# A change to a kernel

A Trainium2 kernel in raw Bass. Each change is traced through the code before it is run; then its result is given, and at the end why.

## The inputs

From the reference program:

~~~python
kernel_name = 'mk_adaln_d1_jaxref_r8_92ca05'
_drawn_inputs = setup_inputs
def setup_inputs(seed: int=0):
    np.random.seed(seed)
    _w = jnp.asarray
    def _L0_attn_setup():
        import jax, jax.numpy as jnp
        import numpy as np
        D_MODEL = 128
        NUM_HEADS = 16
        HEAD_DIM = D_MODEL // NUM_HEADS
        key = jax.random.key(seed)
        ks = jax.random.split(key, 5)
        B, S = (1, 512)
        scale = 0.02
        return {'x': jax.random.normal(ks[0], (B, S, D_MODEL), dtype=jnp.float32), 'w_q': jax.random.normal(ks[1], (D_MODEL, D_MODEL), dtype=jnp.float32) * scale, 'w_k': jax.random.normal(ks[2], (D_MODEL, D_MODEL), dtype=jnp.float32) * scale, 'w_v': jax.random.normal(ks[3], (D_MODEL, D_MODEL), dtype=jnp.float32) * scale, 'w_o': jax.random.normal(ks[4], (D_MODEL, D_MODEL), dtype=jnp.float32) * scale}
    _L0_attn_in = _L0_attn_setup()
    def _L0_ffn_setup():
        import jax, jax.numpy as jnp
        import numpy as np
        SL, BS, HS, FF, E, TOPK = (256, 2, 128, 512, 8, 2)
        key = jax.random.key(seed)
        ks = jax.random.split(key, 6)
        T = SL * BS
        x = jax.random.normal(ks[0], (SL, BS, HS), jnp.float32)
        scores = jax.random.uniform(ks[1], (T, E), jnp.float32)
        expert_weights = jax.random.uniform(ks[2], (T, TOPK), jnp.float32)
        expert_indices = jax.random.randint(ks[3], (T, TOPK), 0, E, jnp.int32)
        w1 = jax.random.normal(ks[4], (E, HS, FF), jnp.float32) * (1.0 / np.sqrt(HS))
        w2 = jax.random.normal(ks[5], (E, FF, HS), jnp.float32) * (1.0 / np.sqrt(FF))
        bias = jnp.zeros((HS,), jnp.float32)
        return dict(x=x, scores=scores, expert_weights=expert_weights, expert_indices=expert_indices, w1=w1, w2=w2, bias=bias)
    _L0_ffn_in = _L0_ffn_setup()
    _L0_c = _w((lambda *s: np.random.randn(*s).astype(np.float32) * 0.05)(2, 128))
    _L0_wmod = _w((lambda *s: np.random.randn(*s).astype(np.float32) * 0.05)(128, 6 * 128) * 128 ** (-0.5))
    _d = {'L0_attn_x': _L0_attn_in['x'], 'L0_attn_w_q': _L0_attn_in['w_q'], 'L0_attn_w_k': _L0_attn_in['w_k'], 'L0_attn_w_v': _L0_attn_in['w_v'], 'L0_attn_w_o': _L0_attn_in['w_o'], 'L0_ffn_scores': _L0_ffn_in['scores'], 'L0_ffn_expert_weights': _L0_ffn_in['expert_weights'], 'L0_ffn_expert_indices': _L0_ffn_in['expert_indices'], 'L0_ffn_w1': _L0_ffn_in['w1'], 'L0_ffn_w2': _L0_ffn_in['w2'], 'L0_ffn_bias': _L0_ffn_in['bias'], 'L0_c': _L0_c, 'L0_wmod': _L0_wmod}
    _x0 = _d['L0_attn_x']
    _d['L0_attn_x'] = jax.random.normal(jax.random.fold_in(jax.random.key(seed), 1), (2, 1024, 128), dtype=_x0.dtype)
    del _x0
    return _d
def setup_inputs(seed=0):
    import zlib
    import numpy as np
    out = dict(_drawn_inputs(seed))
    spreads = {'L0_ffn_bias': (0.0, 0.317)}
    factors = {'L0_attn_w_q': 8.0, 'L0_attn_w_k': 8.0, 'L0_attn_w_v': 8.0, 'L0_attn_w_o': 8.0}
    for name, (base, spread) in spreads.items():
        noise = np.random.default_rng([zlib.crc32(name.encode()), seed]).standard_normal(out[name].shape)
        drawn = base * np.exp(spread * noise) if base else spread * noise
        out[name] = jnp.asarray(drawn.astype(out[name].dtype))
    for name, factor in factors.items():
        out[name] = (out[name] * factor).astype(out[name].dtype)
    return out
~~~

## The kernel

This version passes the check below. Parts that the changes do not touch are left out, as marked.

~~~python
from contextlib import ExitStack
import concourse.bass as bass
from concourse import mybir
F32 = mybir.dt.float32
BF16 = mybir.dt.bfloat16
I32 = mybir.dt.int32
ALU = mybir.AluOpType
ACT = mybir.ActivationFunctionType
AX = mybir.AxisListType
P = 128
EPS = 1e-5
def adaln_block(nc, x, w_q, w_k, w_v, w_o, expert_weights, expert_indices, w1, w2, bias, c, wmod, out):
    B, S, D = x.shape
    H, HD = 16, 8
    assert D == P and H * HD == D
    T = B * S
    NT = T // P
    TB = S // P
    CH = 512
    NCH = T // CH
    CT = CH // P
    E, _, FF = w1.shape
    FT, TOPK = expert_indices.shape
    assert FT == CH
    FB = FF // P
    PARTS = 3
    TERMS = 6
    ROWS = TERMS * HD
    MROWS = 2
    HG = 64
    QH = 4
    G = B * H // QH
    HALVES = S // CH
    U = G * HALVES
    SLOTS = 4
    KT = S // P
    VC = HD + 1
    SCALE = float(HD) ** -0.5
    XB = KT * QH
    MT = QH * CT
    CHAIN = 11
    RSQRT_BITS = 0x5F3759DF
    WARM = 40
    PRING = 4
    ctx = ExitStack()
    with ctx:
        def sb(name, shape, dt=F32):
            return ctx.enter_context(nc.sbuf_tensor(name, shape, dt))
        def sem(name):
            return ctx.enter_context(nc.semaphore(name))
        q_rows = nc.dram_tensor("q_rows", [B * H, ROWS, S], BF16).ap()
        k_rows = nc.dram_tensor("k_rows", [B * H, ROWS, S], BF16).ap()
        gate_rows = nc.dram_tensor("gate_rows", [E, FT], F32).ap()
# ... lines 54 to 69 left out
        gbb_tok = sb("gbb_tok", [P, B, D])
        ident = sb("ident", [P, P])
        ident_b = sb("ident_b", [P, P], BF16)
        ones = sb("ones", [P, P])
        bn = sb("bn", [P, NT, 6])
        mv = sb("mv", [P, NT, 2])
        ve = sb("ve", [P, NT])
        sd = sb("sd", [P, NT])
        rs = sb("rs", [P, 4, NT])
        split = sb("split", [P, NCH, 2, PARTS, CH], BF16)
        resid = sb("resid", [P, 4, CH])
        v_all = sb("v_all", [P, G, KT, QH, VC])
        v_st = sb("v_st", [P, 2, KT, QH, VC])
        q_buf = [sb(f"q_buf{n}", [P, 2, CH], BF16) for n in range(SLOTS)]
        k_buf = [sb(f"k_buf{n}", [P, QH, S], BF16) for n in range(2)]
        negmax = sb("negmax", [P, 2, CT, 2])
        one_rows = sb("one_rows", [MROWS, 2, S], BF16)
        zero_rows = sb("zero_rows", [MROWS, 2, CH], BF16)
        zeros = sb("zeros", [P, CT, 2])
        mparts = sb("mparts", [P, 2, CT, 2, MROWS], BF16)
        mrow_sb = [sb(f"mrow_sb{n}", [2 * MROWS, CH], BF16) for n in range(2)]
        probs = sb("probs", [P, PRING, QH, CH])
        o_sb = sb("o_sb", [P, CH])
        o_rec = sb("o_rec", [P, CT, QH])
        heads = sb("heads", [P, B, HALVES, CT, D])
        heads_t = sb("heads_t", [P, NCH, CH])
        idx_i = sb("idx_i", [P, CT, TOPK], I32)
        idx_f = sb("idx_f", [P, CT, TOPK])
        ew = sb("ew", [P, CT, TOPK])
        hit = sb("hit", [P, E, CT, TOPK])
        gate = sb("gate", [P, CT, E])
        gate_t = sb("gate_t", [E, FT])
        gate_b = sb("gate_b", [P, E, FT])
        h2_t = sb("h2_t", [P, FT])
        w1_sb = [sb(f"w1_sb{n}", [P, FF]) for n in range(2)]
        w2_sb = [sb(f"w2_sb{n}", [P, FB, D]) for n in range(2)]
        act = sb("act", [P, 2, FT])
        acg = sb("acg", [P, 2, FT])
        y_t = sb("y_t", [P, FT])
        credit = sb("credit", [P, 3])
        res = x_sb
        ps = ctx.enter_context(nc.psum_tensor("ps", [P, 8, 512], F32))
        row_scores = [ps[:, 0:2, :], ps[:, 2:4, :]]
        acc = ps[:, 6, :]
        misc = ps[:, 7, :]
        names = ["c_in", "c_turned", "wts_in", "wo_in", "wmod_in", "small_in", "ident_made", "fills_made", "k_filled", "q_cleared", "v_ones", "ones_made", "ident_cleared", "part_low2",
                 "w_turned", "w_turned_sb", "silu", "silu_dve", "mod_mm", "mod_made", "gates_made", "wo_made", "wo_turned",
                 "wo_turned_sb", "stats", "var_ready", "sd_ready", "rstd", "xn_made", "xn_turned", "h_made",
                 "qk_mm", "v_mm", "part_high", "resid_made", "part_mid", "part_low", "v_made", "q_spilled",
                 "k_spilled", "v_staged", "gate_made", "gate_turned", "gate_t_sb", "gate_spilled", "gate_b_in",
                 "gbb_made", "gates_turned", "gbb_tok_made", "x_biased",
                 "row_mm", "max_done", "max_split", "m_turned", "m_copied", "m_rows_a", "m_rows_b",
                 "col_mm", "exp_done", "value_mm", "acc_copied", "o_turned", "o_rec_made", "o_made",
                 "hd_turned", "hd_sb", "proj_mm", "x1_made", "st2", "var2", "sd2", "rstd2", "xn2", "xn2_turned", "h2_made",
                 "w1_in0", "w1_in1", "w2_in0", "w2_in1", "ff1_mm", "gelu_done", "gated", "ff2_mm", "y_sb", "y_turned",
                 "y_added", "stored"]
        s = {n: sem(n) for n in names}
        x_in = [sem(f"x_in{n}") for n in range(NCH)]
        q_in = [sem(f"q_in{n}") for n in range(SLOTS)]
        spilled = [sem(f"spilled{n}") for n in range(8)]
        v_in = [sem(f"v_in{n}") for n in range(2)]
        k_in = [sem(f"k_in{n}") for n in range(2)]
        block = ctx.enter_context(nc.Block())
        x_rows = x.rearrange("b (t p) d -> p (b t) d", p=P)
        out_rows = out.rearrange("b (t p) d -> p (b t) d", p=P)
        q_write = q_rows.rearrange("(b h) (d t) n -> b (h d) t n", b=B, t=TERMS)
        k_write = k_rows.rearrange("(b h) (d t) n -> b (h d) t n", b=B, t=TERMS)
        STEPS = SLOTS * KT
        PROJ = [(0, 1, 4), (0, 0, 5), (1, 1, 0), (1, 0, 6), (2, 1, 5), (3, 1, 4), (2, 0, 5), (3, 0, 4)]
        NP0 = 4
        V_BANK = [7, 4, 6, 6]
        T_BANK = [2, 3, 6, 6]
        PIECES = {-22: ("proj", 4), -21: ("turn", 3), -20: ("proj", 5), -19: ("proj", 6), -16: ("proj", 7),
                  -15: ("value", 2), -14: ("value", 3), -13: ("clear", 0), -4: ("gates", 0), -3: ("gate rows", 0)}
        PREPARE = {-12: 0, -11: 1, -10: 2, -9: 3, -8: 4, -7: 5, -6: 6}
        TAIL = STEPS - LEAD_ROW + 1
        TAIL_PIECES = {TAIL: ("turn", 0), TAIL + 1: ("proj", 0), TAIL + 3: ("turn", 1), TAIL + 4: ("proj", 1),
                       TAIL + 5: ("norm", 0), TAIL + 7: ("turn", 2), TAIL + 8: ("proj", 2)}
        def col_bank(i, q, j):
            return (4, 5, 0, 1)[j] if in_tail(i, q) else 4 + j % 2
        def in_tail(i, q):
            return type(i) is int and i > 0 and q >= TAIL
        def tail_piece(i, q):
            return TAIL_PIECES.get(q, (None, 0)) if in_tail(i, q) else (None, 0)
        def stream(i, q, lead):
            n = q + lead
            unit = i * SLOTS + n // KT
            if n < 0 or (type(unit) is int and unit >= U):
                return None
            return unit, n // KT % SLOTS, n % KT
        def start_of(i, q, lead):
            found = stream(i, q, lead)
            return found if found is not None and found[2] == 0 else None
        def pipeline(eng, step):
            for q in range(-LEAD_ROW, 0):
                step(0, q)
            with eng.Fori(0, U // SLOTS - 1) as i:
                for q in range(STEPS):
                    step(i, q)
            for q in range(STEPS):
                step(U // SLOTS - 1, q)
        def spill(eng, n, ready):
            chunk, is_k, _ = PROJ[n]
            b, at = chunk // HALVES, (chunk % HALVES) * CH
            for at_term, k, part in ((0, 3, 0), (3, 2, 1), (5, 1, 2)) if is_k else ((5, 1, 0), (3, 2, 1), (0, 3, 2)):
                if ready[part]:
                    eng.wait_ge(*ready[part])
                if is_k:
                    src = split[:, chunk, 1, part:part + 1, :].to_broadcast([P, k, CH])
                else:
                    src = split[:, chunk, 0, 0:k, :]
                eng.dma_start((k_write if is_k else q_write)[b][:, at_term:at_term + k, at:at + CH], src).then_inc(spilled[n], 16)
        def load_q(eng, buf, g, half, first=False):
            for par in range(2):
                src = q_rows.rearrange("(g r two) w n -> g two w r n", r=2, two=2)[g, par][:, :, half * CH:(half + 1) * CH]
                eng.dma_start(q_buf[buf][HG * par:HG * par + ROWS, :, :], src).then_inc(q_in[buf], 16)
                if not first:
                    eng.dma_start(q_buf[buf][HG * par + ROWS:HG * par + ROWS + MROWS, :, :], zero_rows[:, :, :]).then_inc(q_in[buf], 16)
        def load_k(eng, buf, g):
            for par in range(2):
                src = k_rows.rearrange("(g r two) w n -> g two w r n", r=2, two=2)[g, par]
                eng.dma_start(k_buf[buf][HG * par:HG * par + ROWS, par::2, :], src).then_inc(k_in[buf], 16)
        def stage_values(eng, buf, g):
            eng.dma_start(v_st[:, buf, :, :, :], v_all[:, g, :, :, :]).then_inc(v_in[buf], 16)
        def send_max_rows(eng, v_next, buf, pair):
            eng.wait_ge(s["m_copied"], 2 * v_next - 1 + pair)
            for par in range(2):
                eng.dma_start(q_buf[buf][HG * par + ROWS:HG * par + ROWS + MROWS, pair, :],
                              mrow_sb[pair][MROWS * par:MROWS * par + MROWS, :]).then_inc(
                                  s["m_rows_b" if pair else "m_rows_a"], 16)
        @block.sync
        def _(sp):
# ... lines 202 to 234 left out
            def step(i, q):
                if type(i) is int and i > 0 and q == TAIL:
                    sp.wait_ge(s["gate_spilled"], 16)
                    sp.dma_start(gate_b[:, :, :], gate_rows.rearrange("(o e) t -> o e t", o=1).to_broadcast([P, E, FT])).then_inc(s["gate_b_in"], 16)
                    for n in range(2):
                        sp.dma_start(w1_sb[n][:, :], w1_v[:, n, :]).then_inc(s[f"w1_in{n}"], 16)
                        sp.dma_start(w2_sb[n][:, :, :], w2_v[:, n, :, :]).then_inc(s[f"w2_in{n}"], 16)
                if start_of(i, q, LEAD_MA):
                    u, t, _ = stream(i, q, LEAD_MA)
                    send_max_rows(sp, u + 1, t, 0)
                if start_of(i, q, LEAD_MB):
                    u, t, _ = stream(i, q, LEAD_MB)
                    send_max_rows(sp, u + 1, t, 1)
                if type(i) is int and q == -12:
                    for n in range(4, 8):
                        spill(sp, n, [(s["part_low2"], n - 3), None, None])
# ... lines 251 to 255 left out
                load = start_of(i, q, LEAD_LOAD)
                if load and not (type(load[0]) is int and load[0] < SLOTS):
                    u, t, _ = load
                    g = i * 2 + (q + LEAD_LOAD) // KT // 2
                    sp.wait_ge(s["col_mm"], (u - 3) * XB)
                    load_q(sp, t, g, t % 2)
                    if t % 2 == 0:
                        sp.wait_ge(s["col_mm"], (u - 2) * XB)
                        load_k(sp, t // 2, g)
                load = start_of(i, q, LEAD_LOAD_V)
                if load and load[1] % 2 == 0 and not (type(load[0]) is int and load[0] < SLOTS):
                    u, t, _ = load
                    sp.wait_ge(s["value_mm"], PRING + KT * (u - 2))
                    stage_values(sp, t // 2, i * 2 + (q + LEAD_LOAD_V) // KT // 2)
            pipeline(sp, step)
            for n in range(1, NCH):
# ... lines 272 to 283 left out
        def _(pool):
# ... lines 285 to 300 left out
            def low2(n):
                chunk, is_k, _ = PROJ[n]
                pool.wait_ge(s["part_mid"], n + 1)
                pool.tensor_tensor(split[:, chunk, is_k, 2, :], resid[:, n % 4, :], split[:, chunk, is_k, 1, :],
                                   ALU.subtract).then_inc(s["part_low2"], 1)
            def split_max(v_next, pair):
                pool.wait_ge(s["max_done"], 2 + MT * (v_next - 1) + (pair + 1) * MT // 2)
                pool.tensor_tensor(mparts[:, pair, :, :, 0], negmax[:, pair, :, :], zeros[:, :, :],
                                   ALU.add).then_inc(s["max_split"], 1)
                pool.wait_ge(s["max_split"], 4 * v_next - 3 + 2 * pair)
                pool.tensor_tensor(mparts[:, pair, :, :, 1], negmax[:, pair, :, :], mparts[:, pair, :, :, 0],
                                   ALU.subtract).then_inc(s["max_split"], 1)
            def step(i, q):
                if start_of(i, q, LEAD_MA):
                    split_max(stream(i, q, LEAD_MA)[0] + 1, 0)
                if start_of(i, q, LEAD_MB):
                    split_max(stream(i, q, LEAD_MB)[0] + 1, 1)
                piece, n = PIECES.get(q, (None, 0))
                if piece == "proj":
                    low2(n)
                if q == -1:
                    pool.wait_ge(s["gbb_tok_made"], 1)
                    pool.wait_ge(s["xn_made"], NT)
                    for n in range(CT, NT):
                        pool.tensor_tensor(x_sb[:, n, :], x_sb[:, n, :], gbb_tok[:, n // TB, :], ALU.add).then_inc(s["x_biased"], 1)
            pipeline(pool, step)
        @block.scalar
        def _(ac):
            ac.dma_start(c_sb[:, :], c).then_inc(s["c_in"], 16)
            for n, w in enumerate((w_q, w_k, w_v)):
                ac.dma_start(w_nat[:, n, :], w).then_inc(s["wts_in"], 16)
            ac.wait_ge(s["c_turned"], 1)
            ac.activation(c_t[:, 0, :], ps[:, 0, 384:384 + B], ACT.Exp, scale=-1.0).then_inc(s["silu"], 1)
            ac.wait_ge(s["w_turned"], 1)
            ac.activation(w_t[:, :, :], ps[:, 7, 0:384].rearrange("p (n d) -> p n d", n=3), ACT.Copy).then_inc(s["w_turned_sb"], 1)
            def modulate(n):
                b = n // HALVES
                ac.wait_ge(s["xn_turned"], n + 1)
                ac.activation(h_t[:, n * CH:(n + 1) * CH], ps[:, T_BANK[n], :], ACT.Identity,
                              bias=mod[:, 0, b:b + 1], scale=mod[:, 1, b:b + 1]).then_inc(s["h_made"], 1)
            def high(n):
                chunk, is_k, bank = PROJ[n]
                ac.wait_ge(s["qk_mm"], n + 1)
                ac.activation(split[:, chunk, is_k, 0, :], ps[:, bank, :], ACT.Copy).then_inc(s["part_high"], 1)
            def mid(n):
                chunk, is_k, _ = PROJ[n]
                ac.wait_ge(s["resid_made"], n + 1)
                ac.activation(split[:, chunk, is_k, 1, :], resid[:, n % 4, :], ACT.Copy).then_inc(s["part_mid"], 1)
            def values(n):
                ac.wait_ge(s["v_ones"], 1)
                ac.wait_ge(s["v_mm"], n + 1)
                for t in range(CT):
                    tile = n * CT + t
                    ac.activation(v_all[:, (tile // TB) * (G // B):(tile // TB + 1) * (G // B), tile % TB, :, 0:HD],
                                  ps[:, V_BANK[n], t * P:(t + 1) * P].rearrange("p (q j d) -> p q j d", q=G // B, j=QH),
                                  ACT.Copy).then_inc(s["v_made"], 1)
            ac.wait_ge(s["mod_made"], 2)
            modulate(0)
            modulate(1)
            high(0)
            for n in range(NP0):
                if n + 1 < NP0:
                    high(n + 1)
                mid(n)
            values(0)
            values(1)
            modulate(2)
            def copy_max(pair, v_next):
                ac.wait_ge(s["m_turned"], 2 * v_next - 1 + pair)
                ac.activation(mrow_sb[pair][:, :], misc_b[0:2 * MROWS, :], ACT.Copy).then_inc(s["m_copied"], 1)
            def copy_acc(u_next):
                ac.wait_ge(s["value_mm"], PRING + KT * u_next)
                ac.activation(o_sb[:, :], acc, ACT.Copy).then_inc(s["acc_copied"], 1)
            def copy_heads(n):
                ac.wait_ge(s["hd_turned"], n + 1)
                ac.activation(heads_t[:, n, :], ps[:, 2, :], ACT.Copy).then_inc(s["hd_sb"], 1)
            misc_b = misc.bitcast(BF16)[:, 0:CH]
            def step(i, q):
                now = stream(i, q, LEAD_COL)
                for j in range(QH):
                    if now:
                        u, _, kt = now
                        if j == 0:
                            ac.wait_ge(s["value_mm"], KT * u + kt + 1)
                        ac.wait_ge(s["col_mm"], XB * u + kt * QH + j + 1)
                        ac.activation(probs[:, kt % PRING, j, :], ps[:, col_bank(i, q, j), :], ACT.Exp,
                                      scale=SCALE).then_inc(s["exp_done"], 1)
                    if j == 2 and start_of(i, q, LEAD_ACC):
                        copy_acc(stream(i, q, LEAD_ACC)[0] + 1)
                if start_of(i, q, LEAD_MA):
                    copy_max(0, stream(i, q, LEAD_MA)[0] + 1)
                if start_of(i, q, LEAD_MB):
                    copy_max(1, stream(i, q, LEAD_MB)[0] + 1)
                piece, n = PIECES.get(q, (None, 0))
                if piece == "turn":
                    modulate(n)
                if piece == "proj":
                    high(n)
                    mid(n)
                if piece == "value":
                    values(n)
                if piece == "clear":
                    ac.wait_ge(s["resid_made"], 8)
                    ac.activation(credit[:, 1:2], ident[:, 0:1], ACT.Copy).then_inc(s["exp_done"], 2)
                if piece == "gates":
                    ac.wait_ge(s["gates_turned"], 1)
                    ac.activation(gbb_tok[:, :, :], misc[:, 0:B * D].rearrange("p (b d) -> p b d", b=B), ACT.Copy).then_inc(s["gbb_tok_made"], 1)
                    ac.activation(wo_t[:, :, :], misc[:, B * D:2 * B * D].rearrange("p (b d) -> p b d", b=B), ACT.Copy).then_inc(s["wo_turned_sb"], 1)
                piece, n = tail_piece(i, q)
                if piece == "turn":
                    copy_heads(n)
                if piece == "norm":
                    ac.wait_ge(s["xn2_turned"], 1)
                    ac.activation(h2_t[:, :], ps[:, 2, :], ACT.Identity, bias=mod[:, 3, 0:1], scale=mod[:, 4, 0:1]).then_inc(s["h2_made"], 1)
            pipeline(ac, step)
            def gelu(i, n):
                g = i * 2 * FB + n
                ac.wait_ge(s["ff1_mm"], g + 1)
                ac.wait_ge(s["gated"], g + 1)
                ac.activation(act[:, n % 2, :], ps[:, n % 2, :], ACT.Gelu).then_inc(s["gelu_done"], 1)
            gelu(0, 0)
            copy_heads(NCH - 1)
            for n in range(1, 2 * FB):
                gelu(0, n)
            with ac.Fori(1, E // 2) as i:
                for n in range(2 * FB):
                    gelu(i, n)
            ac.wait_ge(s["ff2_mm"], E * FB)
            ac.activation(y_t[:, :], ps[:, 2, :], ACT.Identity, bias=gbb[:, 0:1], scale=mod[:, 5, 0:1]).then_inc(s["y_sb"], 1)
        @block.vector
        def _(ve_):
            v = ve_
            def rstd_chain(a, b, var_sem, count, done, base, between=None):
                v.wait_ge(var_sem, count)
                y, half_bits = rs[:, 3, a:b], rs[:, 2, a:b].bitcast(I32)
                v.tensor_scalar(half_bits, ve[:, a:b].bitcast(I32), 1, None, ALU.logical_shift_right).then_inc(done, 1)
                v.wait_ge(done, base + 1)
                v.tensor_scalar(y.bitcast(I32), half_bits, -1, RSQRT_BITS, ALU.mult, ALU.add).then_inc(done, 1)
                for n in range(3):
                    if between:
                        between(n)
                    v.wait_ge(done, base + 2 + 3 * n)
                    v.tensor_tensor(rs[:, 0, a:b], y, ve[:, a:b], ALU.mult).then_inc(done, 1)
                    v.wait_ge(done, base + 3 + 3 * n)
                    v.scalar_tensor_tensor(out=rs[:, 1, a:b], in0=rs[:, 0, a:b], scalar=-0.5, in1=y,
# ... lines 446 to 450 left out
            def statistics(b):
                for t in range(TB):
                    n = b * TB + t
                    if t % CT == 0:
                        v.wait_ge(x_in[n // CT], 16)
                    v.bn_stats(bn[:, n, :], x_sb[:, n, :]).then_inc(s["stats"], 1)
                for t in range(TB):
                    n = b * TB + t
                    v.wait_ge(s["stats"], 2 * TB * b + t + 1)
                    v.bn_aggr(mv[:, n, :], bn[:, n, :]).then_inc(s["stats"], 1)
                v.wait_ge(s["stats"], 2 * TB * (b + 1))
                v.tensor_scalar(ve[:, b * TB:(b + 1) * TB], mv[:, b * TB:(b + 1) * TB, 1], EPS, None, ALU.add).then_inc(s["var_ready"], 1)
            def deviation(b, between=None):
                rstd_chain(b * TB, (b + 1) * TB, s["var_ready"], b + 1, s["rstd"], CHAIN * b, between)
            def normalised(n):
                for t in range(n * CT, (n + 1) * CT):
                    v.tensor_scalar(xn[:, t, :], x_sb[:, t, :], mv[:, t, 0:1], rs[:, 3, t:t + 1],
                                    ALU.subtract, ALU.mult).then_inc(s["xn_made"], 1)
            def residual(n):
                chunk, is_k, bank = PROJ[n]
                v.wait_ge(s["part_high"], n + 1)
                if n > NP0:
                    v.wait_ge(s["part_low2"], n - NP0)
                v.tensor_tensor(resid[:, n % 4, :], ps[:, bank, :], split[:, chunk, is_k, 0, :],
                                ALU.subtract).then_inc(s["resid_made"], 1)
            statistics(0)
            def silu(n):
                if n == 0:
                    v.wait_ge(s["silu"], 1)
                    v.tensor_scalar(c_t[:, 1, :], c_t[:, 0, :], 1.0, None, ALU.add).then_inc(s["silu_dve"], 1)
                    return
                v.wait_ge(s["silu_dve"], n)
                if n == 1:
                    v.reciprocal(c_t[:, 2, :], c_t[:, 1, :]).then_inc(s["silu_dve"], 1)
                else:
                    v.tensor_tensor(c_t[:, 3, :], ps[:, 0, 384:384 + B], c_t[:, 2, :], ALU.mult).then_inc(s["silu_dve"], 1)
            deviation(0, silu)
            normalised(0)
            def modulation(n, a, b, one):
                v.wait_ge(s["mod_mm"], n + 1)
                v.tensor_copy(mod[:, a:b, :], ps[:, 1, a * B:b * B].rearrange("p (n b) -> p n b", b=B)).then_inc(s["mod_made"], 1)
                v.wait_ge(s["mod_made"], 2 * n + 1)
                v.tensor_scalar(mod[:, one, :], mod[:, one, :], 1.0, None, ALU.add).then_inc(s["mod_made"], 1)
# ... lines 494 to 496 left out
            def low(n):
                chunk, is_k, _ = PROJ[n]
                v.wait_ge(s["part_mid"], n + 1)
                v.tensor_tensor(split[:, chunk, is_k, 2, :], resid[:, n % 4, :], split[:, chunk, is_k, 1, :],
                                ALU.subtract).then_inc(s["part_low"], 1)
# ... lines 502 to 540 left out
                    for e in range((n - 4) * E // 2, (n - 3) * E // 2):
                        v.scalar_tensor_tensor(out=hit[:, e, :, :], in0=idx_f[:, :, :], scalar=float(e), in1=ew[:, :, :],
                                               op0=ALU.is_equal, op1=ALU.mult).then_inc(s["gate_made"], 1)
                if n == 6:
                    v.wait_ge(s["gate_made"], 1 + E)
                    v.tensor_reduce(gate[:, :, :].rearrange("p t e -> p e t"), hit[:, :, :, :], AX.X, ALU.add).then_inc(s["gate_made"], 1)
            def row_max(v_next, m):
                v.wait_ge(s["row_mm"], MT * (v_next - 1) + m + 1)
                j, t = m // CT, m % CT
                v.tensor_reduce(negmax[:, j // 2, t, j % 2:j % 2 + 1], row_scores[m % 2].rearrange("p a k -> p (a k)"),
                                AX.X, ALU.max, negate=True).then_inc(s["max_done"], 1)
            def normalise(u_next, b, quad, half):
                o = misc.rearrange("p (t j w) -> p t j w", t=CT, j=QH)
                v.wait_ge(s["o_turned"], u_next)
                v.reciprocal(o_rec[:, :, :], o[:, :, :, HD]).then_inc(s["o_rec_made"], 1)
                v.wait_ge(s["o_rec_made"], u_next)
                v.tensor_tensor(heads[:, b, half, :, bass.ds(quad * QH * HD, QH * HD)].rearrange("p t (j d) -> p t j d", j=QH), o[:, :, :, 0:HD],
                                o_rec[:, :, :].rearrange("p t (j o) -> p t j o", o=1).to_broadcast([P, CT, QH, HD]),
                                ALU.mult).then_inc(s["o_made"], 1)
            def add_projection(n):
                v.wait_ge(s["proj_mm"], n + 1)
                if n == 1:
                    v.wait_ge(s["x_biased"], NT - CT)
                for t in range(CT):
                    v.tensor_tensor(res[:, n * CT + t, :], ps[:, 3, t * P:(t + 1) * P], x_sb[:, n * CT + t, :],
                                    ALU.add).then_inc(s["x1_made"], 1)
            def second_norm():
                for t in range(CT):
                    v.wait_ge(s["x1_made"], t + 1)
                    v.bn_stats(bn[:, t, :], res[:, t, :]).then_inc(s["st2"], 1)
                for t in range(CT):
                    v.wait_ge(s["st2"], t + 1)
                    v.bn_aggr(mv[:, t, :], bn[:, t, :]).then_inc(s["st2"], 1)
                v.wait_ge(s["st2"], 2 * CT)
                v.tensor_scalar(ve[:, 0:CT], mv[:, 0:CT, 1], EPS, None, ALU.add).then_inc(s["var2"], 1)
                rstd_chain(0, CT, s["var2"], 1, s["rstd2"], 0)
                for t in range(CT):
                    v.tensor_scalar(xn[:, t, :], res[:, t, :], mv[:, t, 0:1], rs[:, 3, t:t + 1],
                                    ALU.subtract, ALU.mult).then_inc(s["xn2"], 1)
            def step(i, q):
                now = stream(i, q, LEAD_ROW)
                piece, n = PIECES.get(q - 1, (None, 0))
                if piece == "proj":
                    residual(n)
                if piece == "gate rows":
                    v.wait_ge(s["gate_turned"], 1)
                    v.tensor_copy(gate_t[:, :], misc[0:E, :]).then_inc(s["gate_t_sb"], 1)
                if q in PREPARE:
                    prepare(PREPARE[q])
                if piece == "clear":
                    v.wait_ge(s["v_made"], NT)
                    v.memset(acc, 0.0).then_inc(s["value_mm"], PRING)
                if now:
                    for m in range(2 * now[2], 2 * now[2] + 2):
                        row_max(now[0] + 1, m)
                if start_of(i, q, 0):
                    u, t, _ = stream(i, q, 0)
                    normalise(u + 1, i // 2, i % 2 * 2 + t // 2, t % 2)
                piece, n = tail_piece(i, q)
                if piece == "proj":
                    add_projection(n)
                if piece == "proj" and n == 0:
                    second_norm()
                if piece == "proj" and n == NCH - 2:
                    v.wait_ge(s["gate_b_in"], 16)
                    v.tensor_copy(credit[:, 2:3], ones[:, 0:1]).then_inc(s["gated"], 2)
            pipeline(v, step)
            add_projection(NCH - 1)
            def gates(i):
                for n in range(2 * FB):
                    g = i * 2 * FB + n
                    v.wait_ge(s["gelu_done"], g + 1)
                    v.tensor_tensor(acg[:, n % 2, :], act[:, n % 2, :], gate_b[:, i * 2 + n // FB, :], ALU.mult).then_inc(s["gated"], 1)
            with v.Fori(0, E // 2) as i:
                gates(i)
            v.wait_ge(s["y_turned"], 1)
            for t in range(CT):
                v.tensor_tensor(res[:, t, :], ps[:, 3, t * P:(t + 1) * P], res[:, t, :], ALU.add).then_inc(s["y_added"], 1)
        @block.tensor
        def _(pe):
            pe.wait_ge(s["ident_made"], 2)
            for n in range(WARM):
                pe.matmul(ps[:, 6, 0:P], ident_b[:, :], ident_b[:, :], start=True, stop=True)
            pe.wait_ge(s["c_in"], 16)
            pe.transpose(ps[:, 0, 384:384 + B], c_sb[:, :], ident[0:B, 0:B]).then_inc(s["c_turned"], 1)
            pe.wait_ge(s["wts_in"], 48)
            for n in range(3):
                mm = pe.transpose(ps[:, 7, n * P:(n + 1) * P], w_nat[:, n, :], ident[:, :])
            mm.then_inc(s["w_turned"], 1)
            pe.wait_ge(s["silu_dve"], 3)
            pe.wait_ge(s["wmod_in"], 16)
            def modulation(a, b):
                for n in range(a, b):
                    mm = pe.matmul(ps[:, 1, n * B:(n + 1) * B], wmod_sb[:, n * D:(n + 1) * D], c_t[:, 3, :], start=True, stop=True)
                mm.then_inc(s["mod_mm"], 1)
            def turn_xn(n):
                for t in range(CT):
                    pe.wait_ge(s["xn_made"], n * CT + t + 1)
                    mm = pe.transpose(ps[:, T_BANK[n], t * P:(t + 1) * P], xn[:, n * CT + t, :], ident[:, :])
                mm.then_inc(s["xn_turned"], 1)
            def project(n):
                chunk, is_k, bank = PROJ[n]
                pe.wait_ge(s["h_made"], chunk + 1)
                pe.matmul(ps[:, bank, :], w_t[:, is_k, :], h_t[:, chunk * CH:(chunk + 1) * CH],
                          start=True, stop=True).then_inc(s["qk_mm"], 1)
            def project_v(n):
                for t in range(CT):
                    mm = pe.matmul(ps[:, V_BANK[n], t * P:(t + 1) * P], h_t[:, (n * CT + t) * P:(n * CT + t + 1) * P], w_t[:, 2, :],
                                   start=True, stop=True)
                mm.then_inc(s["v_mm"], 1)
            modulation(0, 2)
            turn_xn(0)
            turn_xn(1)
            pe.wait_ge(s["w_turned_sb"], 1)
            for n in range(NP0):
                project(n)
            pe.wait_ge(s["mod_made"], 1)
            modulation(2, 6)
            project_v(0)
            pe.wait_ge(s["resid_made"], 1)
            project_v(1)
            pe.wait_ge(s["resid_made"], 4)
            turn_xn(2)
            misc_b = misc.bitcast(BF16)[:, 0:CH]
            def row_tile(i, q, m):
                u, buf, _ = stream(i, q, LEAD_ROW)
                j, t = m // CT, m % CT
                if m == 0:
                    loads = i + (q + LEAD_ROW) // STEPS + 1
                    pe.wait_ge(q_in[buf], 64 * loads - 32)
                    if q == -LEAD_ROW:
                        pe.wait_ge(s["k_filled"], 64)
                    if buf % 2 == 0:
                        pe.wait_ge(k_in[buf // 2], 32 * loads)
                pe.wait_ge(s["max_done"], MT * u + m + 1)
                for a in range(S // 512):
                    mm = pe.matmul(row_scores[m % 2][:, a, :], q_buf[buf][:, j // 2, t * P:(t + 1) * P],
                                   k_buf[buf // 2][:, j, a * 512:(a + 1) * 512], start=True, stop=True)
                mm.then_inc(s["row_mm"], 1)
            def col_tile(i, q, j):
                u, buf, kt = stream(i, q, LEAD_COL)
                if kt == 0 and j == 0:
                    pe.wait_ge(s["m_rows_a"], 32 * (u + 1))
                if kt == 0 and j == 2:
                    pe.wait_ge(s["m_rows_b"], 32 * (u + 1))
                if in_tail(i, q) and j == 2:
                    pe.wait_ge(s["max_done"], 2 + MT * U)
                pe.wait_ge(s["exp_done"], XB * u + kt * QH + j + (-1 if in_tail(i, q - 1) else 1))
                pe.matmul(ps[:, col_bank(i, q, j), :], k_buf[buf // 2][:, j, kt * P:(kt + 1) * P], q_buf[buf][:, j // 2, :],
                          start=True, stop=True).then_inc(s["col_mm"], 1)
            def turn_max(v_next, pair):
                pe.wait_ge(s["max_split"], 4 * v_next - 2 + 2 * pair)
                for t in range(CT):
                    mm = pe.transpose(misc_b[0:2 * MROWS, t * P:(t + 1) * P],
                                      mparts[:, pair, t, :, :].rearrange("p j w -> p (j w)"), ident_b[:, :])
                mm.then_inc(s["m_turned"], 1)
            def turn_out(u_next):
                pe.wait_ge(s["acc_copied"], u_next)
                for t in range(CT):
                    mm = pe.transpose(misc[:, t * P:(t + 1) * P], o_sb[:, t * P:(t + 1) * P], ident[:, :])
                mm.then_inc(s["o_turned"], 1)
            def value_tile(i, q):
                u, t, kt = stream(i, q, LEAD_VALUE)
                pe.wait_ge(s["exp_done"], 2 + XB * u + QH * (kt + 1))
                if kt == 0:
                    if t % 2 == 0:
                        pe.wait_ge(v_in[t // 2], 16 * (i + (q + LEAD_VALUE) // STEPS + 1))
                    if type(u) is not int or u > 0:
                        pe.wait_ge(s["acc_copied"], u)
                for j in range(QH):
                    mm = pe.matmul(acc[32 * j:32 * j + VC, :], v_st[:, t // 2, kt, j, :], probs[:, kt % PRING, j, :],
                                   start=(kt == 0), stop=(kt == KT - 1))
                mm.then_inc(s["value_mm"], 1)
            def turn_heads(n):
                b, half = n // HALVES, n % HALVES
                if n > 0:
                    pe.wait_ge(s["hd_sb"], n)
                if n == 2:
                    pe.wait_ge(s["h2_made"], 1)
                for t in range(CT):
                    mm = pe.transpose(ps[:, 2, t * P:(t + 1) * P], heads[:, b, half, t, :], ident[:, :])
                mm.then_inc(s["hd_turned"], 1)
            def project_heads(n):
                pe.wait_ge(s["hd_sb"], n + 1)
                if n > 0:
                    pe.wait_ge(s["x1_made"], n * CT)
                for t in range(CT):
                    mm = pe.matmul(ps[:, 3, t * P:(t + 1) * P], heads_t[:, n, t * P:(t + 1) * P], wo_t[:, n // HALVES, :],
                                   start=True, stop=True)
                mm.then_inc(s["proj_mm"], 1)
            def step(i, q):
                col, row, value = stream(i, q, LEAD_COL), stream(i, q, LEAD_ROW), stream(i, q, LEAD_VALUE)
                if col:
                    col_tile(i, q, 0)
                    col_tile(i, q, 1)
                if value:
                    value_tile(i, q)
                if col:
                    col_tile(i, q, 2)
                    col_tile(i, q, 3)
                if row:
                    row_tile(i, q, 2 * row[2])
                if start_of(i, q, 0):
                    u = stream(i, q, 0)[0]
                    pe.wait_ge(s["m_copied"], 2 * u + 5 if type(u) is not int else min(2 * u + 5, 2 * U))
                    if type(u) is int and u > U - 2:
                        pe.wait_ge(s["o_made"], u)
                    turn_out(u + 1)
                if row:
                    row_tile(i, q, 2 * row[2] + 1)
                if q == -1:
                    pe.wait_ge(s["gate_t_sb"], 1)
                if start_of(i, q, LEAD_MA):
                    u = stream(i, q, LEAD_MA)[0]
                    if type(u) is not int or u > 0:
                        pe.wait_ge(s["m_copied"], 2 * u)
                    turn_max(u + 1, 0)
                if start_of(i, q, LEAD_MB):
                    u = stream(i, q, LEAD_MB)[0]
                    pe.wait_ge(s["m_copied"], 2 * u + 1)
                    if type(u) is not int or u > 1:
                        pe.wait_ge(s["o_made"], u - 1)
                    turn_max(u + 1, 1)
                piece, n = PIECES.get(q, (None, 0))
                if piece == "turn":
                    turn_xn(n)
                if piece == "proj":
                    if n == 5:
                        pe.wait_ge(s["v_made"], 2 * CT)
                    elif n > 5:
                        pe.wait_ge(s["resid_made"], n - 1)
                    project(n)
                if piece == "value":
                    pe.wait_ge(s["v_made"], n * CT)
                    project_v(n)
                if piece == "gates":
                    pe.wait_ge(s["m_copied"], 3)
                    pe.wait_ge(s["gbb_made"], 1 + B)
                    for b in range(B):
                        pe.matmul(misc[:, b * D:(b + 1) * D], gbb_w[:, b, :], ident[:, :], start=True, stop=True)
                    pe.wait_ge(s["wo_made"], B)
                    for b in range(B):
                        mm = pe.transpose(misc[:, (B + b) * D:(B + b + 1) * D], wo_g[:, b, :], ident[:, :])
                    mm.then_inc(s["gates_turned"], 1)
                if piece == "gate rows":
                    pe.wait_ge(s["wo_turned_sb"], 1)
                    pe.wait_ge(s["gate_made"], 2 + E)
                    for t in range(CT):
                        mm = pe.transpose(misc[0:E, t * P:(t + 1) * P], gate[:, t, :], ident[:, :])
                    mm.then_inc(s["gate_turned"], 1)
                piece, n = tail_piece(i, q)
                if piece == "turn":
                    pe.wait_ge(s["max_done"], 2 + MT * U)
                    pe.wait_ge(s["o_made"], min(U, (U // 2) * (n // HALVES + 1)) - (1 if n == NCH - 2 else 0))
                    turn_heads(n)
                if piece == "proj":
                    project_heads(n)
                if piece == "norm":
                    pe.wait_ge(s["hd_sb"], 2)
                    for t in range(CT):
                        pe.wait_ge(s["xn2"], t + 1)
                        mm = pe.transpose(ps[:, 2, t * P:(t + 1) * P], xn[:, t, :], ident[:, :])
                    mm.then_inc(s["xn2_turned"], 1)
                if PIECES.get(q - 1, (None, 0))[0] == "clear":
                    pe.wait_ge(s["value_mm"], PRING)
            pipeline(pe, step)
            def ff1(i, n, count):
                if n % FB == 0:
                    pe.wait_ge(s[f"w1_in{n // FB}"], 16 * (i + 1))
                pe.matmul(ps[:, n % 2, :], w1_sb[n // FB][:, (n % FB) * P:(n % FB + 1) * P], h2_t[:, :],
                          start=True, stop=True).then_inc(s["ff1_mm"], 1)
            def ff2(i, n, start, stop):
                if n % FB == 0:
                    pe.wait_ge(s[f"w2_in{n // FB}"], 16 * (i + 1))
                pe.wait_ge(s["gated"], i * 2 * FB + n + 3)
                pe.matmul(ps[:, 2, :], w2_sb[n // FB][:, n % FB, :], acg[:, n % 2, :], start=start, stop=stop,
                          skip_group_check=True).then_inc(s["ff2_mm"], 1)
            def experts(i, first, last):
                for n in range(2 * FB):
                    if not (last and n == 2 * FB - 1):
                        if n + 1 < 2 * FB:
                            ff1(i, n + 1, None)
                        else:
                            ff1(i + 1, 0, None)
                    ff2(i, n, first and n == 0, last and n == 2 * FB - 1)
            pe.wait_ge(s["exp_done"], 2 + XB * U)
            ff1(0, 0, None)
            pe.wait_ge(s["o_made"], U)
            turn_heads(NCH - 1)
            project_heads(NCH - 1)
# ... lines 831 to 839 left out
LEAD_ACC = 2
LEAD_VALUE = 9
LEAD_COL = LEAD_VALUE + 2
LEAD_MB = LEAD_COL + 3
LEAD_MA = LEAD_MB + 3
LEAD_ROW = LEAD_MB + 8
LEAD_LOAD_V = 24
LEAD_LOAD = 27
_INS = ["L0_attn_x", "L0_attn_w_q", "L0_attn_w_k", "L0_attn_w_v", "L0_attn_w_o", "L0_ffn_expert_weights",
        "L0_ffn_expert_indices", "L0_ffn_w1", "L0_ffn_w2", "L0_ffn_bias", "L0_c", "L0_wmod"]
def kernel(**inputs):
# ... lines 851 to 856 left out
    for name in _INS:
        a = _np.ascontiguousarray(inputs[name])
        arrays[f"in_{name}_dram"] = a
        args.append(nc.dram_tensor(f"in_{name}_dram", a.shape, _mybir.dt.from_np(a.dtype), kind="ExternalInput").ap())
    out = nc.dram_tensor("out_dram", inputs["L0_attn_x"].shape, _mybir.dt.float32, kind="ExternalOutput").ap()
# ... lines 862 to 865 left out
~~~

## The check

Each version is built for the chip and then run in the instruction-level simulator with its race detector on. The run must end, and the outputs must be finite and agree with the reference within bounds. A version can fail by a data race, a semaphore race, a deadlock, NaN or inf, wrong values, a read of memory that it has not written, or a refusal by the build. The simulator fills memory that was never written with NaN and refuses most reads of bytes that still belong to an earlier tile. The race detector takes semaphore waits and drains, with what follows from them, as order. Queue order serves between TensorE's matmuls and transposes, except in the row-tile case below; on another engine it does not order a compute instruction's write after an earlier compute instruction's read, whatever the distance. It also counts as data races, when nothing orders them, two engines on one PSUM bank and 32-partition quadrant, reads included; two matmuls from different row tiles of one tiling mode into one bank and quadrant; and two Pool instructions in which different Q7 cores both read or both write the same 16 partitions, the cores being counted from each operand's start partition. A wait on an engine's compute instruction covers its earlier compute instructions. Most reads of SBUF or PSUM bytes last written under another tensor's name are refused, padding included.

## Change 1, to the kernel above

~~~diff
--- before.py
+++ after.py
@@ -119,7 +119,7 @@
                  "k_spilled", "v_staged", "gate_made", "gate_turned", "gate_t_sb", "gate_spilled", "gate_b_in",
                  "gbb_made", "gates_turned", "gbb_tok_made", "x_biased",
                  "row_mm", "max_done", "max_split", "m_turned", "m_copied", "m_rows_a", "m_rows_b",
-                 "col_mm", "exp_done", "value_mm", "acc_copied", "o_turned", "o_rec_made", "o_made",
+                 "col_mm", "exp_done", "value_mm", "acc_copied", "acc_copied_v", "o_turned", "o_rec_made", "o_made",
                  "hd_turned", "hd_sb", "proj_mm", "x1_made", "st2", "var2", "sd2", "rstd2", "xn2", "xn2_turned", "h2_made",
                  "w1_in0", "w1_in1", "w2_in0", "w2_in1", "ff1_mm", "gelu_done", "gated", "ff2_mm", "y_sb", "y_turned",
                  "y_added", "stored"]
@@ -370,7 +370,7 @@
                 ac.activation(mrow_sb[pair][:, :], misc_b[0:2 * MROWS, :], ACT.Copy).then_inc(s["m_copied"], 1)
             def copy_acc(u_next):
                 ac.wait_ge(s["value_mm"], PRING + KT * u_next)
-                ac.activation(o_sb[:, :], acc, ACT.Copy).then_inc(s["acc_copied"], 1)
+                ac.activation(o_sb[:, 0:CH // 2], acc[:, 0:CH // 2], ACT.Copy).then_inc(s["acc_copied"], 1)
             def copy_heads(n):
                 ac.wait_ge(s["hd_turned"], n + 1)
                 ac.activation(heads_t[:, n, :], ps[:, 2, :], ACT.Copy).then_inc(s["hd_sb"], 1)
@@ -385,12 +385,12 @@
                         ac.wait_ge(s["col_mm"], XB * u + kt * QH + j + 1)
                         ac.activation(probs[:, kt % PRING, j, :], ps[:, col_bank(i, q, j), :], ACT.Exp,
                                       scale=SCALE).then_inc(s["exp_done"], 1)
-                    if j == 2 and start_of(i, q, LEAD_ACC):
+                    if j == 1 and start_of(i, q - 1, LEAD_MA):
+                        copy_max(0, stream(i, q - 1, LEAD_MA)[0] + 1)
+                    if j == 1 and start_of(i, q - 1, LEAD_MB):
+                        copy_max(1, stream(i, q - 1, LEAD_MB)[0] + 1)
+                    if j == 3 and start_of(i, q, LEAD_ACC):
                         copy_acc(stream(i, q, LEAD_ACC)[0] + 1)
-                if start_of(i, q, LEAD_MA):
-                    copy_max(0, stream(i, q, LEAD_MA)[0] + 1)
-                if start_of(i, q, LEAD_MB):
-                    copy_max(1, stream(i, q, LEAD_MB)[0] + 1)
                 piece, n = PIECES.get(q, (None, 0))
                 if piece == "turn":
                     modulate(n)
@@ -590,6 +590,10 @@
                 if piece == "clear":
                     v.wait_ge(s["v_made"], NT)
                     v.memset(acc, 0.0).then_inc(s["value_mm"], PRING)
+                if start_of(i, q, LEAD_ACC):
+                    u = stream(i, q, LEAD_ACC)[0]
+                    v.wait_ge(s["value_mm"], PRING + KT * (u + 1))
+                    v.tensor_copy(o_sb[:, CH // 2:CH], acc[:, CH // 2:CH]).then_inc(s["acc_copied_v"], 1)
                 if now:
                     for m in range(2 * now[2], 2 * now[2] + 2):
                         row_max(now[0] + 1, m)
@@ -696,6 +700,7 @@
                 mm.then_inc(s["m_turned"], 1)
             def turn_out(u_next):
                 pe.wait_ge(s["acc_copied"], u_next)
+                pe.wait_ge(s["acc_copied_v"], u_next)
                 for t in range(CT):
                     mm = pe.transpose(misc[:, t * P:(t + 1) * P], o_sb[:, t * P:(t + 1) * P], ident[:, :])
                 mm.then_inc(s["o_turned"], 1)
@@ -707,6 +712,7 @@
                         pe.wait_ge(v_in[t // 2], 16 * (i + (q + LEAD_VALUE) // STEPS + 1))
                     if type(u) is not int or u > 0:
                         pe.wait_ge(s["acc_copied"], u)
+                        pe.wait_ge(s["acc_copied_v"], u)
                 for j in range(QH):
                     mm = pe.matmul(acc[32 * j:32 * j + VC, :], v_st[:, t // 2, kt, j, :], probs[:, kt % PRING, j, :],
                                    start=(kt == 0), stop=(kt == KT - 1))
@@ -740,14 +746,14 @@
                     col_tile(i, q, 3)
                 if row:
                     row_tile(i, q, 2 * row[2])
+                if row:
+                    row_tile(i, q, 2 * row[2] + 1)
                 if start_of(i, q, 0):
                     u = stream(i, q, 0)[0]
                     pe.wait_ge(s["m_copied"], 2 * u + 5 if type(u) is not int else min(2 * u + 5, 2 * U))
                     if type(u) is int and u > U - 2:
                         pe.wait_ge(s["o_made"], u)
                     turn_out(u + 1)
-                if row:
-                    row_tile(i, q, 2 * row[2] + 1)
                 if q == -1:
                     pe.wait_ge(s["gate_t_sb"], 1)
                 if start_of(i, q, LEAD_MA):
~~~

### Trace

1. The diff, hunk by hunk.
- Hunk 1: adds the semaphore `acc_copied_v`.
- Hunk 2: ScalarE `copy_acc` now reads `acc[:, 0:256]` (PSUM bank 6, all 128 partitions) into `o_sb[:, 0:256]`, and still increments `acc_copied`.
- Hunk 3: ScalarE `copy_max(0)` and `copy_max(1)` move one step later, to `j == 1` (bank 7, `mrow_sb`, `m_turned`, `m_copied`). `copy_acc` moves from `j == 2` to `j == 3`.
- Hunk 4: a new VectorE `tensor_copy` of `acc[:, 256:512]` (bank 6) into `o_sb[:, 256:512]`. It waits on `value_mm` and increments `acc_copied_v`.
- Hunk 5: `turn_out` also waits on `acc_copied_v`.
- Hunk 6: `value_tile` at `kt == 0` also waits on `acc_copied_v`.
- Hunk 7: on TensorE, the second `row_tile` moves ahead of the `turn_out` block (banks 2 and 3, bank 7, `max_done`, `m_copied`, `o_made`).

2. Constants. KT = 8, QH = 4, XB = 32, MT = 16, G = 8, U = 16, STEPS = 32, PRING = 4. The leads are ACC 2, VALUE 9, COL 11, MB 14, MA 17, ROW 22. Let Q = 32i + q. Unit u then has these steps:
- rows at Q = 8u−22 to 8u−15
- `turn_max` pair 0 at 8u−17 and pair 1 at 8u−14
- columns at 8u−11 to 8u−4
- values at 8u−9 to 8u−2
- accumulator copy at 8u−2
- `turn_out` at 8u

Parts of `kernel`, `prepare`, `rstd_chain` and the sync `step` are left out, and nothing below rests on them.

3. Legality of the new operands. Both halves are fp32 of shape [128, 256]. The VectorE copy has one PSUM input and an SBUF output, both starting at partition 0. The offset is 256 × 4 = 1024 bytes, which is element aligned. The partitions of `acc` outside `32j:32j+9` are written under the name `ps` by `v.memset(acc, 0.0)` at q = −12, earlier on VectorE. That memset supplies the first 4 counts of `value_mm`, so every read of `acc` finds written bytes.

4. Do both halves come after the matmuls and before the next ones? ScalarE waits `value_mm >= PRING + KT * u_next` with u_next = u+1. VectorE waits `value_mm >= PRING + KT * (u + 1)`. For u = 0 both values are 12, for u = 7 both are 68, and for u = 15 both are 132. The final count is 4 + 16 × 8 = 132, so the last wait can be met. The next `start=True` write, `value_tile` of unit u+1 at Q = 8u−1, waits `acc_copied >= u+1` and `acc_copied_v >= u+1`. TensorE is therefore kept off bank 6 on both sides. `turn_out(u+1)` waits on both semaphores before reading `o_sb`. The next VectorE write of `o_sb` waits on a `value_mm` count from matmuls queued after that `turn_out`, which covers it.

5. Are the two halves ordered against each other? `acc = ps[:, 6, :]` is one bank of 512 fp32 columns. Both readers span all four quadrants of it.
- ScalarE, unit 0, Q = −2, j = 3: it waits `col_mm >= 32·1 + 1·4 + 4 = 40` and runs the Exp. It then waits `value_mm >= 12` and copies.
- VectorE, Q = −2: in this step it first handles `PIECES.get(-3)` = "gate rows" (wait on `gate_turned`, copy to `gate_t`). It then waits `value_mm >= 12` and copies.

VectorE never waits on `acc_copied`, and ScalarE never waits on `acc_copied_v`. What remains is a possible order through TensorE.

6. Does ScalarE's copy follow VectorE's indirectly? The latest TensorE work that ScalarE knows of is `col_tile(3)` at Q = −2. TensorE's waits up to that point include `max_done` from `row_tile` at Q = −3, where n = 19, u = 2, m = 6 and 7. The larger wait is `max_done >= 32 + 7 + 1 = 40`. With the offset of 2 used in the other `max_done` waits, this is `row_max` of m = 5, issued in VectorE's step Q = −4. TensorE's wait on `gate_t_sb` stands at `q == -1`, later, and that copy precedes the new one anyway. The first wait on `acc_copied_v` is at Q = −1, after `col_tile(3)` of Q = −2. Nothing carries VectorE's copy to ScalarE's.

7. Does VectorE's copy follow ScalarE's indirectly? VectorE knows TensorE up to `value_tile` at Q = −2. That instruction waited `exp_done >= 2 + 0 + 4·8 = 34`, the last Exp of unit 0, issued at Q = −4. The two `col_tile` calls before it waited `exp_done >= 37` and `>= 38`, which are Exps of Q = −3. All of these precede `copy_acc` at Q = −2. The two reads are thus unordered in both directions. The Trainium skill, page "PSUM — Partial Sum Buffer", states that a ScalarE read and a VectorE read on one bank and quadrant collide even at disjoint columns. The check counts two engines on one bank and quadrant as a data race, reads included. The same pattern repeats at Q = 8u−2 for u = 1 to 15.

8. Can the delayed `copy_max` deadlock before Q = −2?
- Pair 0 of unit 0 is turned at Q = −17 and copied at Q = −16. TensorE waits `m_copied >= 1` at Q = −14, after that copy.
- Pair 1 is copied at Q = −13 (count 2), and `m_rows_b` is needed at Q = −11.
- Unit 1 pair 0 waits `m_copied >= 2` at Q = −9 and is copied at Q = −8, j = 1. That copy follows Exps that need only columns 0 and 1 of Q = −8.
- The "gates" piece at Q = −4 waits `m_copied >= 3`, which is met.

Every TensorE wait listed here points to an earlier step, so no cycle is likely here.

9. Does the delay open bank 7 at "gates"? Unit 1 pair 1 is turned at Q = −6 and now copied at Q = −5, j = 1 (count 4). The gates matmuls overwrite `misc` at Q = −4 with only `m_copied >= 3` waited. However, `col_tile(2)` at Q = −4 has u = 0, kt = 7 and waits `exp_done >= 28 + 2 + 1 = 31`. Exp number k leaves the count at k + 3, so 31 is k = 28, which is Q = −4, j = 0. That Exp follows the copy on ScalarE, and the wait covers it. This suspicion closes.

10. The `turn_out` block at Q = 8u waits `m_copied >= 2u+5`, which is pair 0 of unit u+2. That pair is turned at 8u−1 and now copied at 8u, j = 1. The copy needs columns 0 and 1 of step 8u, and TensorE issues those before the wait. For u = 0 the count is 5, and for u = 14 and 15 it is capped at 32. The copy of step q+1 never lands on q = 0 for pair 1. For pair 0 at q = 0, `stream(i, -1, 17)` gives n = 16 and a valid unit.

11. Hunk 7. The second `row_tile` at Q = 8u waits on the `row_max` two tiles back, from VectorE's step 8u−1. VectorE runs both `row_max` calls of step 8u before `normalise` waits on `o_turned`. TensorE therefore reaches `turn_out` without needing `normalise`. `turn_max` pair 1 at 8u+2 keeps its `o_made` wait before it rewrites bank 7.

12. Weighing. The unordered pair on bank 6 from steps 5 to 7 exists on every schedule, because no wait chain joins the two reads. It is first met at Q = −2 of the prologue. The deadlock and bank 7 suspicions before that point closed in steps 8 and 9, and the later reorderings closed in steps 10 and 11. The build should accept the operands. The forecast is a data race: a PSUM bank conflict between ScalarE's `copy_acc` and VectorE's new `tensor_copy` on bank 6.

Verdict before the run: it fails with a data race (chance of passing: 3 in 100).

### Result

The version failed with a data race.

~~~text
PsumBankConflict: PSUM bank conflict (core 0): Activation READ(ps) and the earlier DVE READ(ps) both use PSUM bank 6, partitions 0-31, and nothing orders them: the earlier instruction is DVE instruction #154 and engine Activation is only synchronized with DVE instructions through #150.
Prior Instruction I-1992 : DVE TensorCopy wait:S[value_mm]>=12 out=[dt.float32@o_sb_set+256:[[512, 128], [1, 256]]] in=[dt.float32@ps_set+3328:[[4096, 128], [1, 256]]]  update:S[acc_copied_v]++1
Current Instruction I-724 : ACT Activation wait:S[value_mm]>=12 out=[dt.float32@o_sb_set:[[512, 128], [1, 256]]] in=[dt.float32@ps_set+3072:[[4096, 128], [1, 256]], 0, 1, 0] func=ActivationFunctionType.Copy  update:S[acc_copied]++1
~~~

## Trying a fix

Steps 5 to 7 found this fault. The message's DVE READ with `acc_copied_v` is VectorE's `tensor_copy`; its Activation READ with `acc_copied` is `copy_acc`. Both wait `value_mm` at 12 on bank 6, and ScalarE knows DVE only through #150, not #154.

~~~diff
--- before.py
+++ after.py
@@ -371,4 +371,5 @@
             def copy_acc(u_next):
                 ac.wait_ge(s["value_mm"], PRING + KT * u_next)
+                ac.wait_ge(s["acc_copied_v"], u_next)
                 ac.activation(o_sb[:, 0:CH // 2], acc[:, 0:CH // 2], ACT.Copy).then_inc(s["acc_copied"], 1)
             def copy_heads(n):
~~~

VectorE's copy for unit u brings `acc_copied_v` to u+1, exactly `u_next`, so ScalarE reads bank 6 afterwards for all 16 units. VectorE's next copy already follows through TensorE's wait on `acc_copied`. The added risk is a deadlock, but VectorE's copy precedes its `row_max` calls of that step and needs only `value_tile`, issued without `copy_acc` of that unit. A second fault hidden in the moved bank 7 copies remains possible but looks unlikely. Chance of passing: 92 in 100.

The patched version passed the check.

The pass confirms that ScalarE's wait on `acc_copied_v` orders the two reads and brings no deadlock; the patched version was not run on a chip. It cures the fault. It gives up the overlap of the two half copies, which the same quadrants of one bank do not allow; the split, the delayed `copy_max` and the reordered `row_tile` stay. The forecast's "needs only `value_tile`" is too narrow: at Q = −2 VectorE first waits on `gate_turned`. A wait on `acc_copied` before VectorE's copy is another place to mend.

## Why change 1 failed

Two engines must be ordered per bank and quadrant, reads included, whatever the columns. The rule comes from the message and from the Trainium skill, page "PSUM — Partial Sum Buffer"; the two agree. Before the change ScalarE alone copied the whole bank.

A chip could be harmed too if the two reads overlap in time (not run): that page reports an error status and mostly wrong read data when two such reads overlap.

The trace in hindsight. Steps 5 to 7 decided it, and they hold: the result confirms the pair and meets no earlier fault. Step 2's remark that nothing below rests on left-out parts is too wide: step 6 took the offset of 2 on `max_done` from the other waits, since the increments that supply it are not printed. The trace named no second fault, and the patched version showed none. It keeps the delayed `copy_max` and the reordered `row_tile`, and its pass agrees with steps 8 to 11 in the simulator.

To carry over. When the evacuation of a PSUM tile is split by columns between ScalarE and VectorE, check whether the halves share a bank and quadrant; a common wait on the producer does not order the two readers, so one must be ordered after the other's completion, by a direct wait or through a chain of waits.
